# A change to a kernel

A Trainium2 kernel in raw Bass. Each change is traced through the code before it is run; then its result is given, and at the end why.

## The inputs

From the reference program:

~~~python
kernel_name = 'mk_early_fusion_embed_d1_tok_img768_r4_867a82'
~~~

The reference program's inputs, by name, type and shape:

~~~text
x: float32 [32, 3, 96, 96]
x_txt: int32 [32, 128]
L0_tok_stem_w: float32 [96, 3, 4, 4]
L0_tok_stem_b: float32 [96]
L0_tok_bn1_g: float32 [96]
L0_tok_bn1_b: float32 [96]
L0_tok_bn1_m: float32 [96]
L0_tok_bn1_v: float32 [96]
L0_tok_off_w: float32 [32, 96, 4, 4]
L0_tok_off_b: float32 [32]
L0_tok_dcn_w: float32 [192, 96, 4, 4]
L0_tok_dcn_b: float32 [192]
L0_tok_bn2_g: float32 [192]
L0_tok_bn2_b: float32 [192]
L0_tok_bn2_m: float32 [192]
L0_tok_bn2_v: float32 [192]
L0_txt_weight: float32 [50257, 192]
L0_attn_Wq: float32 [192, 192]
L0_attn_bq: float32 [192]
L0_attn_Wk: float32 [192, 192]
L0_attn_bk: float32 [192]
L0_attn_Wv: float32 [192, 192]
L0_attn_bv: float32 [192]
L0_attn_Wo: float32 [192, 192]
L0_attn_bo: float32 [192]
L0_ffn_w1: float32 [512, 192, 16]
L0_ffn_w2: float32 [192, 512, 16]
~~~

## The kernel

This version passes the check below. Parts that the changes do not touch are left out, as marked.

~~~python
from contextlib import ExitStack
import concourse.bass as bass
from concourse import mybir
ALU = mybir.AluOpType
ACT = mybir.ActivationFunctionType
F32 = mybir.dt.float32
F32R = mybir.dt.float32r
BF16 = mybir.dt.bfloat16
I32 = mybir.dt.int32
AX_X = mybir.AxisListType.X
P = 128
B = 32
D = 192
# ... lines 14 to 16 left out
TAPS = K * K
HS = 24
PIX = HS * HS
HO = 6
VIS = HO * HO
TXT = 128
TOK = VIS + TXT
ROWS = TOK // 2
PAIRS = B // 2
# ... lines 26 to 31 left out
PIXC = ROWC * HS
NPIXC = -(-HS // ROWC)
PADPIX = NPIXC * PIXC
LASTPIX = PIX - (NPIXC - 1) * PIXC
# ... lines 36 to 46 left out
VT = B * VIS // P
OT = ALL // P
class Step:
    def __init__(self, engine, sem, base=0):
        self.engine, self.sem, self.base, self.n = engine, sem, base, 0
    def mark(self, ins):
        ins.then_inc(self.sem, 1)
        self.n += 1
        return self.n
    def after(self, n):
        self.engine.wait_ge(self.sem, self.base + n)
    def run(self, ins):
        self.after(self.mark(ins))
def memories(nc, stack):
    def sb(name, shape, dt=F32):
        return stack.enter_context(nc.sbuf_tensor(name, shape, dt))
    def ps(name, shape):
        return stack.enter_context(nc.psum_tensor(name, shape, F32))
    def sem(name):
        return stack.enter_context(nc.semaphore(name))
# ... lines 67 to 78 left out
        sb, ps, sem = memories(nc, stack)
        self.pix_neg = sb("pixel_neg", [P, NPIXC + 1])
        self.ident = front.ident
        self.rows = sb("deform_rows", [P, 2, D])
# ... lines 83 to 112 left out
class Text:
    GROUP = 4
    PACED = 12
    CHUNKS = B // GROUP
    STEPS = 3 + GROUP + 1 + GROUP + 1
    def __init__(self, nc, stack, txt_scr, table, room):
        sb, ps, sem = memories(nc, stack)
        self.txt_scr, self.table = txt_scr, table
# ... lines 121 to 126 left out
        self.idx_in, self.emb_in = sem("text_index_in"), [sem(f"text_in{c}") for c in range(self.CHUNKS)]
        self.step, self.ready = sem("text_step"), sem("text_ready")
        self.out = [sem(f"text_out{u}") for u in range(2)]
    def form(self, nc, dve, c):
# ... lines 131 to 147 left out
        nc.vector.tensor_tensor(q, e, q, ALU.add).then_inc(self.ready, 1)
    def gather(self, pool, b):
        pool.indirect_dma_start(self.emb[:, b, :], None, self.table,
                                bass.IndirectOffsetOnAxis(self.idx[:, b:b + 1], 0)).then_inc(self.emb_in[b // self.GROUP], 16)
    def store(self, engine, c):
        engine.wait_ge(self.ready, c + 1)
# ... lines 154 to 156 left out
def fold_norms(nc, dve, s, pow_done, vec, std, inv, half, shift):
# ... lines 158 to 160 left out
    dve.wait_ge(pow_done, 1)
# ... lines 162 to 169 left out
def stem_phase(nc, c, patches, stem_w, vec_in, ident_in, inv, shift, hT_all, by_pixel, room, pixel_out, pix_scr, text, txt_idx):
    UP = P // 2
    K1 = PATCH + 1
    with ExitStack() as stack:
        sb, ps, sem = memories(nc, stack)
# ... lines 175 to 180 left out
        ident = sb("stem_identity", [P, P])
        turned = ps("stem_turned", [P, 512])
# ... lines 183 to 193 left out
        block = stack.enter_context(nc.Block())
        @block.sync
        def _(sp):
# ... lines 197 to 200 left out
            sp.dma_start(ident[:], ident_in).then_inc(vectors_in, 16)
            def load(p, u):
                for i in range(2):
                    sp.dma_start(patch[u][UP * i:UP * i + PATCH, 0:PIX],
                                 patches[:, bass.ds(2 * p + i, 1), :].rearrange("p b n -> p (b n)")
                                 ).then_inc(patch_in[u], 16)
# ... lines 207 to 218 left out
            for p in range(PAIRS - RING):
                turn(p // RING, p % RING)
                for dst, src, done in c.loads[p:p + 1] if p < c.FIRST else ():
                    sp.dma_start(dst, src).then_inc(done, 16)
# ... lines 223 to 225 left out
        def _(pool):
            pool.memset(half[:, :], -0.5).then_inc(zeroed, 1)
            pool.memset(w_rows[:], 0.0).then_inc(zeroed, 1)
            pool.dma_start(text.idx[:, :], txt_idx).then_inc(text.idx_in, 16)
            pool.wait_ge(zeroed, 2)
            pool.wait_ge(bn, 1)
            pool.tensor_tensor(inv[0:C1, :], std[0:C1, :], half[0:C1, :], ALU.pow).then_inc(bn_pow, 1)
            pool.wait_ge(text.idx_in, 16)
            for p in range(text.PACED):
                pool.wait_ge(pix_done, 2 * p + 2)
                text.gather(pool, p)
        @block.vector
        def _(dve):
# ... lines 239 to 248 left out
            nc.vector.tensor_copy(w[:, 0:C1], turned[:, 0:C1]).then_inc(w_ready, 1)
            nc.vector.tensor_copy(w[:, C1:P], turned[:, 0:P - C1]).then_inc(w_ready, 1)
            def pair(t, u):
                p = RING * t + u
                for i in range(2):
                    dve.wait_ge(chan_read, 2 * p + i + 1)
                    y = hT_all[0:C1, bass.ds((2 * p + i) * PIX, PIX)]
                    nc.vector.scalar_tensor_tensor(y, y, SLOPE, y, ALU.mult, ALU.max).then_inc(chan_ready, 1)
                for i in range(2):
                    dve.wait_ge(pix_read, 2 * p + i + 1)
                    y = by_pixel[u][0:PIXC, i, :]
                    nc.vector.scalar_tensor_tensor(y, y, SLOPE, y, ALU.mult, ALU.max).then_inc(pix_ready, 1)
            with dve.Fori(0, PAIRS // RING) as t:
                for u in range(RING):
                    pair(t, u)
        @block.tensor
        def _(pe):
            pe.wait_ge(w_scaled, 4)
            nc.tensor.transpose(turned[:, 0:C1], w_rows[0:C1].rearrange("p i k -> p (i k)"),
                                ident[0:C1, 0:C1]).then_inc(w_turned, 1)
            pe.wait_ge(w_ready, 2)
            def pair(t, u, first=False):
                p = RING * t + u
                pe.wait_ge(patch_in[u], 32 * t + 32)
                x = [patch[u][UP * i:UP * (i + 1), :] for i in range(2)]
                of = [w[UP * i:UP * (i + 1), :] for i in range(2)]
                for h in range(2):
                    for i in range(2):
                        if h == 0 and not first:
                            pe.wait_ge(chan_read, 2 * p + i - 1)
                        last = nc.tensor.matmul(chan[:, i, h, 0:PIX // 2], of[i],
                                                x[i][:, h * PIX // 2:(h + 1) * PIX // 2], start=True, stop=True)
                        if h == 1:
                            last.then_inc(chan_done, 1)
                for part in range(NPIXC):
                    for i in range(2):
                        if part == 0 and not first:
                            pe.wait_ge(pix_read, 2 * p + i - 1)
                        last = nc.tensor.matmul(pix[0:PIXC, i, part * C1:(part + 1) * C1],
                                                x[i][:, part * PIXC:(part + 1) * PIXC],
                                                of[i][:, 0:C1], start=True, stop=True)
                        if part == NPIXC - 1:
                            last.then_inc(pix_done, 1)
            for u in range(RING):
                pair(0, u, u == 0)
            with pe.Fori(1, PAIRS // RING) as t:
                for u in range(RING):
                    pair(t, u)
        @block.scalar
        def _(act):
            def pair(t, u, first=False):
                p = RING * t + u
                for i in range(2):
                    act.wait_ge(chan_done, 2 * p + i + 1)
                    y = hT_all[0:C1, bass.ds((2 * p + i) * PIX, PIX)].rearrange("p (h n) -> p h n", h=2)
                    nc.scalar.activation(y, chan[0:C1, i, :, 0:PIX // 2], ACT.Copy).then_inc(chan_read, 1)
                for i in range(2):
                    act.wait_ge(pix_done, 2 * p + i + 1)
                    if i == 0 and not first:
                        act.wait_ge(pixel_out[u], 32 * t)
                    nc.scalar.activation(by_pixel[u][0:PIXC, i, :], pix[0:PIXC, i, 0:NPIXC * C1],
                                         ACT.Copy).then_inc(pix_read, 1)
            for u in range(RING):
                pair(0, u, True)
            with act.Fori(1, PAIRS // RING) as t:
                for u in range(RING):
                    pair(t, u)
def offset_phase(nc, c, inv, shift, hT_all, pixel_out, room, pos_scr, text, chunks):
# ... lines 317 to 319 left out
    with ExitStack() as stack:
        sb, ps, sem = memories(nc, stack)
# ... lines 322 to 325 left out
        pos = room[:, 0:GI * VIS]
# ... lines 327 to 333 left out
        block = stack.enter_context(nc.Block())
        @block.sync
        def _(sp):
            for n in chunks:
                text.store(sp, n)
            sp.wait_ge(pos_ready, 1)
            for g in range(NG):
                sp.dma_start(pos_scr[g * GI:(g + 1) * GI, :].rearrange("b (c n) -> c b n", n=VIS),
                             pos[g * C2:(g + 1) * C2, :].rearrange("c (b n) -> c b n", n=VIS)).then_inc(pos_out, 16)
# ... lines 343 to 348 stand in the diff
                act.dma_start(dst, src).then_inc(done, 16)
            act.wait_ge(c.attend_in, c.attend_count)
            for raw, high, low in zip(c.raw, c.high, c.low):
                nc.scalar.activation(high[:], raw[:, 0:2, :], ACT.Copy).then_inc(w_high, 1)
                nc.scalar.activation(low[:, 1, :], raw[:, 2, :], ACT.Copy).then_inc(w_high, 1)
        @block.gpsimd
        def _(pool):
            pool.memset(ones[:], 1.0).then_inc(ones_set, 1)
            pool.wait_ge(ones_set, 1)
            pool.memset(c.ones_row[D1:P, :], 1.0).then_inc(ones_set, 1)
            for b in range(text.PACED, 2 * text.PACED):
                text.gather(pool, b)
        @block.tensor
        def _(pe):
            pe.wait_ge(c.offset_in, 64)
            taps = hT_all[0:C1, :].rearrange("p (b i r j s) -> p r s b i j", b=B, i=HO, r=K, j=HO, s=K)
            for kk in range(TAPS):
                for g in range(NG):
                    last = nc.tensor.matmul(acc[g * C2:(g + 1) * C2, 0:GI * VIS], w[0:C1, kk, :],
                                            taps[:, kk // K, kk % K, g * GI:(g + 1) * GI],
                                            start=(kk == 0), stop=(kk == TAPS - 1))
            last.then_inc(conv_done, 1)
            pe.wait_ge(ones_set, 1)
            pe.wait_ge(diag_ready, 4)
            for j in range(4):
                last = nc.tensor.matmul(spread[:, j * C1:(j + 1) * C1], ones[0:C1, :], diag[0:C1, j, :],
                                        start=True, stop=True)
            last.then_inc(spread_ready, 1)
        @block.vector
        def _(dve):
            dve.wait_ge(c.offset_in, 64)
            for j in range(4):
                of = (inv, shift)[j // 2]
                nc.vector.tensor_scalar(diag[0:C1, j, :], c.ident[0:C1, 0:C1], of[0:C1, j % 2 + 1:j % 2 + 2], None,
                                        ALU.mult).then_inc(diag_ready, 1)
            for n in chunks:
                text.form(nc, dve, n)
# ... lines 386 to 398 left out
            nc.vector.scalar_tensor_tensor(pos[:, :], acc[:, 0:GI * VIS], bias[:, 0:1], base[:, :],
                                           ALU.add, ALU.add).then_inc(pos_ready, 1)
            dve.wait_ge(spread_ready, 1)
            nc.vector.tensor_copy(c.rows[:], spread[:, 0:2 * D].rearrange("p (j d) -> p j d", j=2)
                                  ).then_inc(rows_ready, 1)
            dve.wait_ge(rows_ready, 1)
def sample_phase(nc, c, front, spare, pos_scr, pix_scr, samp_all, text, chunks):
    S2 = SAMPLES // 2
    with ExitStack() as stack:
        sb, ps, sem = memories(nc, stack)
        neg = c.pix_neg
        pos = [front.room[:, u * 2 * SAMPLES:(u + 1) * 2 * SAMPLES] for u in range(2)]
        h = [y[:].rearrange("p a n -> p (a n)")[:, 0:NPIXC * C1] for y in (front.x, front.xn)]
# ... lines 412 to 423 left out
        block = stack.enter_context(nc.Block())
        @block.sync
        def _(sp):
            def load(b, u):
                sp.dma_start(pos[u][0:PIXC, :], pos_scr[bass.ds(b, 1), :].rearrange("a n -> (a n)")
                             .partition_broadcast(PIXC)).then_inc(pos_in[u], 16)
            for u in range(2):
                load(u, u)
            for n in chunks:
                text.store(sp, n)
            with sp.Fori(1, B // 2) as t:
                for u in range(2):
                    sp.wait_ge(dist, 2 * t + u - 1)
                    load(2 * t + u, u)
        @block.gpsimd
        def _(pool):
            def load(b, u):
                pool.dma_start(h[u][0:PIXC, :], pix_scr[bass.ds(b, 1), :, :].rearrange("b p n -> p (b n)")
                               ).then_inc(h_in[u], 16)
            for u in range(2):
                load(u, u)
            for b in range(2 * text.PACED, B):
                text.gather(pool, b)
            with pool.Fori(1, B // 2) as t:
                for u in range(2):
                    pool.wait_ge(product, 2 * t + u - 1)
                    load(2 * t + u, u)
        @block.vector
        def _(dve):
            def weigh(t, u, first):
                s = Step(dve, clipped, 2 * (2 * t + u))
                dve.wait_ge(dist, 2 * t + u + 1)
                s.mark(nc.vector.tensor_scalar(hx[u][0:PIXC, :], hx[u][0:PIXC, :], 1.0, 1.0, ALU.min, ALU.subtract))
                s.run(nc.vector.tensor_scalar(dy[u][0:PIXC], dy[u][0:PIXC], 1.0, 1.0, ALU.min, ALU.subtract))
                if not first:
                    dve.wait_ge(product, 2 * t + u - 1)
                nc.vector.tensor_tensor(wt[0:PIXC, u], dy[u][0:PIXC],
                                        hx[u][0:PIXC, :].rearrange("p (a n) -> p a n", a=1)
                                        .to_broadcast([PIXC, NPIXC, SAMPLES]), ALU.mult).then_inc(weights, 1)
            for n in chunks:
                text.form(nc, dve, n)
            for u in range(2):
                weigh(0, u, True)
            with dve.Fori(1, B // 2) as t:
                for u in range(2):
                    weigh(t, u, False)
        @block.scalar
        def _(act):
# ... lines 472 to 482 left out
            def store(t, u):
                act.wait_ge(product, 2 * t + u + 1)
                nc.scalar.activation(
                    samp_all[0:C1, :, bass.ds((2 * t + u) * VIS, VIS)],
                    acc[0:C1, u, :, 0:S2].rearrange("p h (k n) -> p h k n", n=VIS), ACT.Copy).then_inc(stored, 1)
            distances(0, 0, True)
            distances(0, 1, True)
            with act.Fori(1, B // 2) as t:
# ... lines 491 to 495 left out
        @block.tensor
        def _(pe):
            def image(t, u, first):
                pe.wait_ge(h_in[u], 16 * t + 16)
                pe.wait_ge(weights, 2 * t + u + 1)
                if not first:
                    pe.wait_ge(stored, 2 * t + u - 1)
                for half in range(2):
                    for part in range(NPIXC):
                        rows = PIXC if part < NPIXC - 1 else LASTPIX
                        last = nc.tensor.matmul(acc[0:C1, u, half, 0:S2], h[u][0:rows, part * C1:(part + 1) * C1],
                                                wt[0:rows, u, part, half * S2:(half + 1) * S2],
                                                start=(part == 0), stop=(part == NPIXC - 1))
                last.then_inc(product, 1)
            for u in range(2):
                image(0, u, True)
# ... lines 512 to 518 stand in the diff
        acc = ps("deform_acc", [P, 4, 512])
# ... lines 520 to 537 stand in the diff
            for t in range(VT):
                if t >= 4:
                    pe.wait_ge(step, 3 * (t - 4) + 1)
                for kk in range(TAPS):
                    last = nc.tensor.matmul(acc[:, t % 4, 0:D], samp_all[0:C1, kk, t * P:(t + 1) * P],
                                            w[0:C1, kk, :], start=(kk == 0), stop=(kk == TAPS - 1))
                last.then_inc(product, 1)
        @block.vector
        def _(dve):
            rows = c.rows
            s = Step(dve, step)
            for t in range(VT):
                dve.wait_ge(product, t + 1)
                y = tok[:, t, :]
                s.run(nc.vector.tensor_tensor(y, acc[:, t % 4, 0:D], rows[:, 0, :], ALU.mult))
                s.run(nc.vector.tensor_tensor(y, y, rows[:, 1, :], ALU.add))
                s.run(nc.vector.scalar_tensor_tensor(y, y, SLOPE, y, ALU.mult, ALU.max))
# ... lines 555 to 560 stand in the diff
    s.after(4)
    dve.sem_inc(held, 1)
    for n in range(4):
        last = s.mark(nc.vector.bn_aggr(mv[0:ROWS, n, :], stats[0:ROWS, n, :]))
    s.after(last)
    s.mark(nc.vector.tensor_scalar(ve[0:ROWS, :], mv[0:ROWS, :, 1], EPS, None, ALU.add))
def layer_rest(nc, dve, s, pow_done, pow_count, x, xn, mv, ve, rstd, tmp):
    s.n = LN_VAR
    dve.wait_ge(pow_done, pow_count)
    s.run(nc.vector.tensor_tensor(tmp[0:ROWS, :], rstd[0:ROWS, :], rstd[0:ROWS, :], ALU.mult))
    s.run(nc.vector.tensor_tensor(tmp[0:ROWS, :], tmp[0:ROWS, :], ve[0:ROWS, :], ALU.mult))
    s.run(nc.vector.tensor_scalar(tmp[0:ROWS, :], tmp[0:ROWS, :], -0.5, 1.5, ALU.mult, ALU.add))
    s.run(nc.vector.tensor_tensor(rstd[0:ROWS, :], rstd[0:ROWS, :], tmp[0:ROWS, :], ALU.mult))
    for n in range(4):
        last = nc.vector.tensor_scalar(xn[0:ROWS, n, 0:D], x[0:ROWS, n, :], mv[0:ROWS, n, 0:1],
                                       rstd[0:ROWS, n:n + 1], ALU.subtract, ALU.mult)
        if n < 3:
            s.mark(last)
# ... lines 579 to 584 stand in the diff
    def __init__(self, nc, stack):
        sb, ps, sem = memories(nc, stack)
        self.room = sb("spline_front", [P, self.ROOM])
        self.n, self.t, self.a, self.b = (self.room[:, k * 4 * HID:(k + 1) * 4 * HID] for k in range(4))
        self.ident = sb("identity_all", [P, P])
        self.x = sb("spline1_x", [P, 4, D])
        self.xn = sb("spline1_xn", [P, 4, 2 * D0])
        self.stats, self.mv = sb("spline1_stats", [P, 4, 6]), sb("spline1_mv", [P, 4, 2])
        self.ve, self.rstd, self.tmp, self.minus_half = (sb(f"spline1_{k}", [P, 4]) for k in ("ve", "rstd", "tmp", "half"))
        self.bias1, self.bias2, self.fold = sb("spline1_offset", [P, self.S1]), sb("spline2_offset", [P, 4]), sb("spline_fold", [P, 3])
# ... lines 595 to 600 stand in the diff
            sem(f"spline_{k}") for k in ("s_ready", "n_ready", "fold_ready", "t_ready"))
        self.a2_ready, self.b_ready, self.b2_ready = (sem(f"spline_{k}") for k in ("a2_ready", "b_ready", "b2_ready"))
        self.outer_ready, self.inner_ready, self.v_ready = (sem(f"spline_{k}") for k in ("outer", "inner", "v_ready"))
# ... lines 604 to 607 left out
    def numbers(self, pool):
        pool.memset(self.minus_half[:, :], -0.5).then_inc(self.half_set, 1)
        for n, v in enumerate((-6.0, -4.0, -2.0)):
            pool.memset(self.fold[:, n:n + 1], v).then_inc(self.fold_set, 1)
    def load(self, engine, h_scr, t):
        engine.dma_start(self.x[0:ROWS], h_scr[bass.ds(t * PT, PT), :].rearrange("(n p) d -> p n d", p=ROWS)
                         ).then_inc(self.x_in, 16)
    def power(self, pool, t):
        pool.wait_ge(self.ln, LN_STEPS * t + LN_VAR)
        pool.tensor_tensor(self.rstd[0:ROWS, :], self.ve[0:ROWS, :], self.minus_half[0:ROWS, :], ALU.pow
                           ).then_inc(self.pow_done, 1)
    def double(self, pool, t):
# ... lines 620 to 625 stand in the diff
    def norm_out(self, nc, dve, t, first=False):
        if not first:
            dve.wait_ge(self.xT_ready, t)
        layer_rest(nc, dve, Step(dve, self.ln, LN_STEPS * t), self.pow_done, t + 1, self.x, self.xn, self.mv, self.ve,
                   self.rstd, self.tmp).then_inc(self.xn_ready, 1)
    def turn(self, nc, pe, xT, t, first=False):
        pe.wait_ge(self.xn_ready, t + 1)
# ... lines 633 to 635 left out
        for i in range(2):
            for n in range(4):
                last = nc.tensor.transpose(xT[:, i, n * ROWS:(n + 1) * ROWS],
                                           self.xn[0:ROWS, n, i * D0:(i + 1) * D0], self.ident[0:ROWS, 0:ROWS])
# ... lines 640 to 676 left out
def attend_phase(nc, c, front, a, vis_scr, txt_scr, h_scr, w_raw, w1_in, total_scr, rec_scr):
# ... lines 678 to 684 left out
    with ExitStack() as stack:
        sb, ps, sem = memories(nc, stack)
        (wqh, wkh, wvh), (wql, wkl, wvl) = c.high, c.low
        wo, wo_in = sb("attend_wo", [P, HG, D]), sem("attend_wo_in")
        ident, piecer, maskr = c.ident, c.piecer, c.maskr
        pickr, minus_low, xe = c.pickr, c.minus_low, c.xe
        minus_half = sb("attend_half", [P, 4])
        x = [sb(f"attend_x{u}", [P, 4, D]) for u in range(2)]
        resid = [sb(f"attend_resid{u}", [P, 4, D]) for u in range(2)]
        xn = sb("attend_xn", [P, 4, D])
        stats, mv = sb("attend_stats", [P, 4, 6]), sb("attend_mv", [P, 4, 2])
        ve, rstd, tmp = (sb(f"attend_{k}", [P, 4]) for k in ("ve", "rstd", "tmp"))
        xh, xl, xr = (sb(f"attend_x_{k}", [P, PT], F32R) for k in ("high", "low", "rest"))
# ... lines 698 to 705 left out
        total = [c.rows[:, i, 0:PART] for i in range(2)]
# ... lines 707 to 713 left out
        dve_held, pe_held = sem("attend_dve_held"), sem("attend_pe_held")
        half_set = sem("attend_half_set")
        zeros_set = sem("attend_zeros")
        x_high = sem("attend_x_high")
        x_in = [sem(f"attend_x_in{u}") for u in range(2)]
        resid_in = [sem(f"attend_resid_in{u}") for u in range(2)]
        ln, pow_done, xn_ready = sem("attend_ln"), sem("attend_pow"), sem("attend_xn_ready")
        filled = [sem(f"spare_filled{i}") for i in range(2)]
# ... lines 722 to 730 left out
        block = stack.enter_context(nc.Block())
# ... lines 732 to 737 left out
        def use(t, k):
            n = len(START["X"] + START["Q"] + START["K"] + START["V"]) // 2 - k % 2 + NX // 2 * t + k // 2
            if isinstance(t, int):
                n += t == 0 and k < Y[k % 2]
                past = [j for j in range(NX) if j not in Y] if t == PAIRS else SKIPPED if t == PAIRS - 1 else []
                n -= sum(j < k and j % 2 == k % 2 for j in past)
                n -= sum(j % 2 == k % 2 for j in SKIPPED) if t == PAIRS else 0
# ... lines 745 to 767 stand in the diff
                sp.wait_ge(mix_ready, 2 * t + i + 1)
                sp.dma_start(total_scr[i], mixed[i][DH:P:32, :]).then_inc(total_out[i], 16)
# ... lines 770 to 777 left out
            def inverses_in(t, i):
                sp.wait_ge(rec_out[i], 16 * t + 16)
                for j in range(4):
                    sp.dma_start(spread[i][32 * j:32 * j + 32, :],
# ... lines 782 to 788 stand in the diff
                    sums_out(t, i)
                    sums_in(t, i)
# ... lines 791 to 802 left out
                leave(sp, PAIRS - 2 + u, u)
            for u in range(2):
# ... lines 805 to 811 stand in the diff
                pool.memset(va[u][:, :, :, 0:DH], 0.0).then_inc(zeros_set, 1)
                pool.memset(va[u][:, :, :, DH:32], 1.0).then_inc(zeros_set, 1)
# ... lines 814 to 823 stand in the diff
                front.power(pool, t)
                front.double(pool, t)
        @block.vector
# ... lines 827 to 840 stand in the diff
                dve.wait_ge(by_query, 4 * a + q + 1)
                nc.vector.tensor_reduce(mx[0:ROWS, n, 2 * h:2 * h + 2, 0:HG],
# ... lines 843 to 847 left out
            def low(at, count, dst, high, factor):
                bank, c = at
                cols = dst.shape[-1]
                dve.wait_ge(split, count)
                nc.vector.scalar_tensor_tensor(dst, high.bitcast(F32), factor, xb[:, bank, 0:cols], ALU.mult,
                                               ALU.add).then_inc(emptied[bank], 1)
            def low_x(t, i, at):
                bank, c = at
                dve.wait_ge(x_high, 3 * t + (1, 3)[i])
                dst, high = ((xl, xh), (xr, xr))[i]
                rows, to = ((slice(0, D0), slice(0, D0)), (slice(0, D1), slice(D1, P)))[i]
                nc.vector.tensor_tensor(dst[to, :], xb[rows, bank, 0:PT], high[rows, :].bitcast(F32),
# ... lines 860 to 873 left out
            def residual(tt, u, i, at):
                bank, c = at
                dve.wait_ge(filled[bank], c + 1)
                dve.wait_ge(resid_in[u], 48 * tt + 48)
                if i == 0 and not (isinstance(tt, int) and tt == 0):
# ... lines 879 to 884 left out
            def pair(tt, u, first=False, more=True, more2=True):
                t = 2 * tt + u
                last = isinstance(t, int) and t == PAIRS - 1
                spline = isinstance(t, int) and t == PAIRS - 2
                v = 1 - u
                splits = SPLIT0 + SPLITS * t
                for i in range(2):
# ... lines 892 to 895 left out
                    if i == 1 and more2:
                        norm_in(tt + 1, u)
                    if i == 1 and spline:
                        front.norm_in(nc, dve, 0)
# ... lines 900 to 917 left out
                    if i == 1 and more2:
                        norm_out(tt + 1, u, use(t, X[1]))
                    if i == 1 and spline:
                        front.norm_out(nc, dve, 0, True)
                    if i == 0 and more:
                        low_q(v, 2, use(t, Q[2]), splits + 3)
                    if i == 0 or more:
                        low_max(use(t, MAX[i]), splits + (8 if i == 1 else 4 if more else 1))
# ... lines 926 to 933 stand in the diff
                low_q(0, g, start(START["Q"][g]), g + 1)
            for g in range(HG):
# ... lines 936 to 940 left out
            norm_in(0, 1)
            norm_out(0, 1, start(START["X"][1]))
            pair(0, 0, first=True)
            pair(0, 1)
            with dve.Fori(1, PAIRS // 2 - 1) as tt:
                for u in range(2):
                    pair(tt, u)
            pair(PAIRS // 2 - 1, 0, more2=False)
            pair(PAIRS // 2 - 1, 1, more=False, more2=False)
            n, t, a, b = (y[:, 0:front.S1 * PT] for y in (front.n, front.t, front.a, front.b))
            front.norm_in(nc, dve, 1)
            weigh(PAIRS - 1, 0)
            front.norm_out(nc, dve, 1)
# ... lines 954 to 961 left out
        @block.scalar
        def _(act):
            def turned(i, at):
                bank, c = at
                rows = (D0, D1)[i]
                act.wait_ge(filled[bank], c + 1)
                for dst in ((xh,), (xr, xe))[i]:
                    nc.scalar.activation(dst[0:rows, :], xb[0:rows, bank, 0:PT], ACT.Copy).then_inc(x_high, 1)
            def high(dst, at):
                bank, c = at
                act.wait_ge(filled[bank], c + 1)
                nc.scalar.activation(dst, xb[:, bank, 0:dst.shape[-1]], ACT.Copy).then_inc(split, 1)
            def values(u, i, at):
                bank, c = at
                act.wait_ge(filled[bank], c + 1)
# ... lines 977 to 979 left out
            def mix_out(a, i, at, first):
                bank, c = at
                act.wait_ge(filled[bank], c + 1)
# ... lines 983 to 991 left out
            def pair(tt, u, first=False, more=True, more2=True):
                t = 2 * tt + u
                v = 1 - u
                last = isinstance(t, int) and t == PAIRS - 1
                for i in range(2):
                    expo(2 * t + i, 0)
                    if i == 0:
                        load(act, resid[u], resid_in[u], t)
                        if last:
                            act.wait_ge(front.xn_ready, 1)
                            act.wait_ge(h_out[1], 16)
                            front.load(act, h_scr, 1)
                        if more:
# ... lines 1005 to 1011 stand in the diff
                        act.wait_ge(front.fold_set, 3)
                        act.wait_ge(front.xT_ready, 1)
                        front.positions(nc, act, sc, front.t, 0)
                    elif isinstance(t, int) and t == PAIRS - 3:
                        act.wait_ge(h_out[0], 16)
                        front.load(act, h_scr, 0)
# ... lines 1018 to 1034 left out
            for i in range(2):
                turned(i, start(START["X"][i]))
# ... lines 1037 to 1044 left out
            pair(0, 0, first=True)
            pair(0, 1)
            with act.Fori(1, PAIRS // 2 - 2) as tt:
                for u in range(2):
                    pair(tt, u)
            for u in range(2):
                pair(PAIRS // 2 - 2, u, more2=u == 0)
            pair(PAIRS // 2 - 1, 0, more2=False)
            pair(PAIRS // 2 - 1, 1, more=False, more2=False)
# ... lines 1054 to 1059 left out
        @block.tensor
        def _(pe):
            pe.wait_ge(zeros_set, 5)
            def claim(at):
                bank, c = at
                if not (isinstance(c, int) and c == 0):
                    pe.wait_ge(emptied[bank], c)
                return bank
            def read(*at):
                for bank, c in at:
# ... lines 1070 to 1082 stand in the diff
                y, c = xb[:, bank, 0:PT], slice(g * P, (g + 1) * P)
                nc.tensor.matmul(y, high[:, 0, c], xh[:], start=True, stop=False)
                nc.tensor.matmul(y, high[:, 0, c], xl[:], start=False, stop=False)
                nc.tensor.matmul(y, low[:, 0, c], xh[:], start=False, stop=False)
                nc.tensor.matmul(y, high[:, 1, c], xr[:], start=False, stop=False)
                nc.tensor.matmul(y, low[0:D1 + 2, 1, c], xe[0:D1 + 2, :], start=False,
                                 stop=True).then_inc(filled[bank], 1)
            def values(i, at):
# ... lines 1091 to 1099 left out
                last.then_inc(filled[bank], 1)
            def queries_scores(a, u, i, q, first=False):
# ... lines 1102 to 1104 left out
                for g in range(HG):
                    for k in (k1[u], k2[u]):
                        for j in range(2):
                            r = slice(64 * h + 32 * j, 64 * h + 32 * j + 32)
                            nc.tensor.matmul(sc[0:ROWS, j, g * TOK:(g + 1) * TOK],
                                             q1[u][r, g, i * TOK + n * ROWS:i * TOK + (n + 1) * ROWS],
                                             k[r, g, i * TOK:(i + 1) * TOK],
                                             start=(g == 0 and k is k1[u]), stop=False)
# ... lines 1113 to 1123 left out
            def keys_scores(a, u, i, c, most, first=False):
                if not (first and c == 0):
                    pe.wait_ge(exped, 2 * a + c)
                for g in range(HG):
                    for k in (k1[u], k2[u]):
                        for j in range(4):
                            r = slice(32 * j, 32 * j + 32)
                            nc.tensor.matmul(tp[0:ROWS, j, g * TOK:(g + 1) * TOK],
                                             k[r, g, i * TOK + c * ROWS:i * TOK + (c + 1) * ROWS],
                                             q1[u][r, g, i * TOK:(i + 1) * TOK],
                                             start=(g == 0 and k is k1[u]), stop=False)
# ... lines 1135 to 1143 left out
            def turn_max(a, at):
                bank = claim(at)
                pe.wait_ge(doubled, a + 1)
                for n in range(2):
                    last = nc.tensor.transpose(xb[:, bank, n * ROWS:(n + 1) * ROWS],
                                               mx[0:ROWS, n, :, :].rearrange("p j g -> p (j g)"),
                                               ident[0:ROWS, 0:ROWS])
                last.then_inc(filled[bank], 1)
            def mix(a, u, i, c, at):
# ... lines 1153 to 1160 left out
                if c == 1:
                    last.then_inc(filled[bank], 1)
            def project_out(a, i, at):
# ... lines 1164 to 1170 left out
                last.then_inc(filled[bank], 1)
# ... lines 1172 to 1179 left out
            def pair(tt, u, first=False, more=True):
# ... lines 1181 to 1250 left out
def spline_phase(nc, front, a, h_scr, hid_scr, out, w_raw, w1_in):
# ... lines 1252 to 1263 left out
    with ExitStack() as stack:
        sb, ps, sem = memories(nc, stack)
# ... lines 1266 to 1281 left out
        bias2, x, xn = front.bias2, front.x, front.xn
# ... lines 1283 to 1294 left out
        xn_ready, twice, xT_ready = front.xn_ready, front.twice, front.xT_ready
# ... lines 1296 to 1304 left out
        block = stack.enter_context(nc.Block())
        @block.sync
        def _(sp):
            def reload(t):
                sp.wait_ge(xn_ready, t)
                front.load(sp, h_scr, t)
            def leave(t):
                for m in range(MC):
                    sp.wait_ge(emptied, MC * t + m + 1)
                    sp.dma_start(hid_scr[:, m, bass.ds(t * PT, PT)], hid[m][:]).then_inc(hid_out[m], 16)
            def load_x(q, u):
                sp.dma_start(x2[u], hid_scr[:, :, bass.ds(q * P, P)]).then_inc(x2_in[u], 16)
            def load_h(q, u):
                sp.dma_start(h[u], h_scr[bass.ds(q * P, P), :]).then_inc(h_in[u], 16)
# ... lines 1319 to 1329 left out
            sp.wait_ge(xn_ready, PAIRS)
# ... lines 1331 to 1339 left out
            def move_h(q, u, more=True):
                sp.wait_ge(y_ready, q + 1)
                sp.dma_start(out[bass.ds(q * P, P), :], y[u]).then_inc(y_out[u], 16)
# ... lines 1343 to 1364 left out
        def _(pool):
            with pool.Fori(2, PAIRS) as t:
                front.power(pool, t)
                front.double(pool, t)
        @block.vector
        def _(dve):
# ... lines 1371 to 1388 left out
            def take2(q, u, i):
# ... lines 1390 to 1392 left out
                for dst, n, v in ((f_high[i], n_[u][:, 0:SPLIT], v_high[u][:].bitcast(F32)),
                                  (f_low[i], n_[u][:, 0:SPLIT], v_low[u][:].bitcast(F32)),
                                  (f_rest[i], n_[u][:, SPLIT:C2_], b_[u][:, SPLIT:C2_])):
                    nc.vector.scalar_tensor_tensor(dst[:], n, MAGIC + i, v, ALU.is_equal, ALU.mult).then_inc(f_ready, 1)
# ... lines 1397 to 1469 left out
        def _(act):
# ... lines 1471 to 1563 left out
        def _(pe):
# ... lines 1565 to 1611 left out
            with pe.Fori(1, PAIRS - 2) as k:
# ... lines 1613 to 1617 left out
            with pe.Fori(1, OT // 2) as tt:
# ... lines 1619 to 1621 left out
def program(nc, a, out):
    def scratch(name, *shape):
        return nc.dram_tensor(name, shape, F32, kind="Internal").ap()
    txt_scr = scratch("txt_scr", B * TXT, D)
    pos_scr = scratch("pos_scr", B, 2 * SAMPLES)
    pix_scr = scratch("pix_scr", B, PIXC, NPIXC * C1)
    vis_scr = scratch("vis_scr", B * VIS, D)
    h_scr = scratch("h_scr", ALL, D)
    hid_scr = scratch("hid_scr", P, HID // P, ALL)
    with ExitStack() as stack:
        sb, ps, sem = memories(nc, stack)
        w1_in = sem("spline1_w_in")
        front = SplineFront(nc, stack)
        with ExitStack() as early:
# ... lines 1636 to 1638 left out
            w_dcn = flat[:, 0:TAPS * D].rearrange("p (k d) -> p k d", d=D)
            text = Text(nc, early, txt_scr, a["table"], flat[:, TAPS * D:])
            c.more = ((w_dcn[0:C1], a["dcn_w"], c.dcn_in),)
            tokens(nc, c, text, w_dcn, a, front, pos_scr, pix_scr, vis_scr)
            attend_phase(nc, c, front, a, vis_scr, txt_scr, h_scr, w_raw, w1_in, scratch("total_scr", 2, 4, HG * TOK),
                         scratch("rec_scr", 2, 4, HG * TOK))
        spline_phase(nc, front, a, h_scr, hid_scr, out.rearrange("b n d -> (b n) d"), w_raw, w1_in)
def tokens(nc, c, text, w_dcn, a, front, pos_scr, pix_scr, vis_scr):
    room = front.room
    with ExitStack() as outer:
        sb = memories(nc, outer)[0]
        inv, shift = sb("norm_scale", [P, 3]), sb("norm_shift", [P, 3])
        with ExitStack() as stack:
# ... lines 1652 to 1657 left out
            stem_phase(nc, c, a["patches"], a["stem_w"], a["norm_vec"], a["identity"], inv, shift, hT_all,
                       by_pixel, room[:, RING * n:], pixel_out, pix_scr, text, a["txt_idx"])
            offset_phase(nc, c, inv, shift, hT_all, pixel_out, room[:, RING * (n + PADPIX):], pos_scr, text, (0,))
        with ExitStack() as stack:
# ... lines 1662 to 1668 stand in the diff
    def rep(*v):
        v = np.stack([np.asarray(x) for x in v])
        return np.broadcast_to(v[None], (P,) + v.shape)
# ... lines 1672 to 1678 left out
    def chunks(w):
# ... lines 1680 to 1685 left out
    def biased(w, b):
        r = chunks(w)
# ... lines 1688 to 1692 left out
    to = np.arange(32)[:, None, None] + 32 * np.arange(3)[:, None]
# ... lines 1694 to 1708 left out
    return {
# ... lines 1710 to 1730 left out
        "off_grid": np.tile(grid.reshape(2 * TAPS, VIS), (4, 8)),
# ... lines 1732 to 1745 left out
~~~

## The check

Each version is built for the chip and then run in the instruction-level simulator with its race detector on. The run must end, and the outputs must be finite and agree with the reference within bounds. A version can fail by a data race, a semaphore race, a deadlock, NaN or inf, wrong values, a read of memory that it has not written, or a refusal by the build. The simulator fills memory that was never written with NaN and refuses most reads of bytes that still belong to an earlier tile. The race detector takes semaphore waits and drains, with what follows from them, as order. Queue order serves between TensorE's matmuls and transposes, except in the row-tile case below; on another engine it does not order a compute instruction's write after an earlier compute instruction's read, whatever the distance. It also counts as data races, when nothing orders them, two engines on one PSUM bank and 32-partition quadrant, reads included; two matmuls from different row tiles of one tiling mode into one bank and quadrant; and two Pool instructions in which different Q7 cores both read or both write the same 16 partitions, the cores being counted from each operand's start partition. A wait on an engine's compute instruction covers its earlier compute instructions. Most reads of SBUF or PSUM bytes last written under another tensor's name are refused, padding included.

## Change 1, to the kernel above

~~~diff
--- before.py
+++ after.py
@@ -343,6 +343,8 @@
             for u in range(RING):
                 sp.wait_ge(pixel_out[u], 32 * (PAIRS // RING))
             sp.wait_ge(pos_out, 16 * NG)
+            for n in chunks:
+                sp.wait_ge(text.out[n % 2], 16)
         @block.scalar
         def _(act):
             for dst, src, done in c.loads[c.FIRST:]:
@@ -512,7 +514,7 @@
             with pe.Fori(1, B // 2) as t:
                 for u in range(2):
                     image(t, u, False)
-def deform_phase(nc, c, w, samp_all, vis_scr, text, chunks):
+def deform_phase(nc, c, front, w, samp_all, vis_scr, text, chunks):
     with ExitStack() as stack:
         sb, ps, sem = memories(nc, stack)
         tok = sb("deform_tokens", [P, VT, D])
@@ -520,18 +522,25 @@
         product = sem("deform_product")
         step = sem("deform_step")
         tok_ready = sem("deform_ready")
-        tok_out = sem("deform_out")
+        tok_out, first_out = sem("deform_out"), sem("deform_first_out")
         block = stack.enter_context(nc.Block())
         @block.sync
         def _(sp):
             for t in range(VT):
                 sp.wait_ge(tok_ready, t + 1)
-                sp.dma_start(vis_scr[t * P:(t + 1) * P, :], tok[:, t, :]).then_inc(tok_out, 16)
+                sp.dma_start(vis_scr[t * P:(t + 1) * P, :], tok[:, t, :]).then_inc(tok_out if t else first_out, 16)
+                if t == 1:
+                    sp.wait_ge(first_out, 16)
+                    front.first_load(sp, vis_scr, text.txt_scr)
                 if t < len(chunks):
                     text.store(sp, chunks[t])
-            sp.wait_ge(tok_out, 16 * VT)
+            sp.wait_ge(tok_out, 16 * (VT - 1))
             for u in range(2):
                 sp.wait_ge(text.out[u], 16 * (text.CHUNKS // 2))
+        @block.gpsimd
+        def _(pool):
+            front.numbers(pool)
+            front.first_power(pool)
         @block.tensor
         def _(pe):
             pe.wait_ge(c.dcn_in, 16)
@@ -555,6 +564,10 @@
                 dve.sem_inc(tok_ready, 1)
                 if t < len(chunks):
                     text.form(nc, dve, chunks[t])
+                if t == 5:
+                    front.first_norm_in(nc, dve)
+                if t == 6:
+                    front.first_norm_out(nc, dve)
 def layer_stats(nc, dve, s, held, x, stats, mv, ve):
     for n in range(4):
         s.mark(nc.vector.bn_stats(stats[0:ROWS, n, :], x[0:ROWS, n, :]))
@@ -579,6 +592,14 @@
     return last
 LN_VAR = 9
 LN_STEPS = 16
+def pair_rows(engine, vis_scr, txt_scr, dst, done, t):
+    b, rest = bass.ds(2 * t, 2), ROWS - VIS
+    vis = vis_scr.rearrange("(b v) d -> v b d", v=VIS)
+    txt = txt_scr.rearrange("(b v) d -> v b d", v=TXT)
+    even, odd = dst[:, 0:4:2, :], dst[:, 1:4:2, :]
+    engine.dma_start(even[0:VIS], vis[:, b, :]).then_inc(done, 16)
+    engine.dma_start(even[VIS:ROWS], txt[0:rest, b, :]).then_inc(done, 16)
+    engine.dma_start(odd[0:ROWS], txt[rest:TXT, b, :]).then_inc(done, 16)
 class SplineFront:
     S1 = 6
     ROOM = 4 * 4 * HID
@@ -595,6 +616,8 @@
         self.dve_held, self.pool_held = sem("spline1_dve_held"), sem("spline1_pool_held")
         self.const_in, self.half_set, self.fold_set = sem("spline_const_in"), sem("spline1_half_set"), sem("spline_fold_set")
         self.x_in = sem("spline1_x_in")
+        self.first_in, self.first_ln, self.first_pow, self.first_held, self.first_ready = (
+            sem(f"first_{k}") for k in ("in", "ln", "pow", "held", "ready"))
         self.ln, self.pow_done, self.xn_ready, self.twice = (sem(f"spline1_{k}") for k in ("ln", "pow", "xn_ready", "twice"))
         self.xT_ready = sem("spline1_xT_ready")
         self.s_ready, self.n_ready, self.fold_ready, self.t_ready = (
@@ -620,6 +643,19 @@
         pool.wait_ge(self.xn_ready, t + 1)
         pool.sem_inc(self.pool_held, 1)
         pool.tensor_copy(self.xn[0:ROWS, :, D:2 * D0], self.xn[0:ROWS, :, D0:D]).then_inc(self.twice, 1)
+    def first_load(self, engine, vis_scr, txt_scr):
+        pair_rows(engine, vis_scr, txt_scr, self.x, self.first_in, 0)
+    def first_power(self, pool):
+        pool.wait_ge(self.half_set, 1)
+        pool.wait_ge(self.first_ln, LN_VAR)
+        pool.tensor_tensor(self.rstd[0:ROWS, :], self.ve[0:ROWS, :], self.minus_half[0:ROWS, :], ALU.pow
+                           ).then_inc(self.first_pow, 1)
+    def first_norm_in(self, nc, dve):
+        dve.wait_ge(self.first_in, 48)
+        layer_stats(nc, dve, Step(dve, self.first_ln), self.first_held, self.x, self.stats, self.mv, self.ve)
+    def first_norm_out(self, nc, dve):
+        layer_rest(nc, dve, Step(dve, self.first_ln), self.first_pow, 1, self.x, self.xn, self.mv, self.ve,
+                   self.rstd, self.tmp).then_inc(self.first_ready, 1)
     def norm_in(self, nc, dve, t):
         dve.wait_ge(self.x_in, 16 * t + 16)
         layer_stats(nc, dve, Step(dve, self.ln, LN_STEPS * t), self.dve_held, self.x, self.stats, self.mv, self.ve)
@@ -745,23 +781,15 @@
             return k % 2, n
         def start(k):
             return k % 2, k // 2
-        vis = vis_scr.rearrange("(b v) d -> v b d", v=VIS)
-        txt = txt_scr.rearrange("(b v) d -> v b d", v=TXT)
         def load(engine, dst, done, t):
-            b = bass.ds(2 * t, 2)
-            rest = ROWS - VIS
-            even, odd = dst[:, 0:4:2, :], dst[:, 1:4:2, :]
-            engine.dma_start(even[0:VIS], vis[:, b, :]).then_inc(done, 16)
-            engine.dma_start(even[VIS:ROWS], txt[0:rest, b, :]).then_inc(done, 16)
-            engine.dma_start(odd[0:ROWS], txt[rest:TXT, b, :]).then_inc(done, 16)
+            pair_rows(engine, vis_scr, txt_scr, dst, done, t)
         def leave(engine, t, u):
             engine.wait_ge(h_ready, 2 * t + 2)
             engine.dma_start(h_scr[bass.ds(t * PT, PT), :].rearrange("(n p) d -> p n d", p=ROWS),
                              h2[u][0:ROWS]).then_inc(h_out[u], 16)
         @block.sync
         def _(sp):
-            for u in range(2):
-                load(sp, x[u], x_in[u], u)
+            load(sp, x[1], x_in[1], 1)
             sp.dma_start(wo[:], a["wo"]).then_inc(wo_in, 16)
             sp.dma_start(w_raw[:], a["w1"].rearrange("p i (h r) o -> p (i h) (r o)", h=2)).then_inc(w1_in, 16)
             def sums_out(t, i):
@@ -782,7 +810,6 @@
                                  rec_scr[i, j:j + 1, :].rearrange("a n -> (a n)").partition_broadcast(32)
                                  ).then_inc(spread_in[i], 16)
             front.consts(sp, a)
-            sp.wait_ge(xn_ready, 1)
             load(sp, x[0], x_in[0], 2)
             with sp.Fori(0, PAIRS - 1) as t:
                 for i in range(2):
@@ -805,7 +832,6 @@
                 sp.wait_ge(h_out[u], 16 * (PAIRS // 2))
         @block.gpsimd
         def _(pool):
-            front.numbers(pool)
             pool.memset(minus_half[:, :], -0.5).then_inc(half_set, 1)
             pool.memset(mx[:], 0.0).then_inc(zeros_set, 1)
             for u in range(2):
@@ -814,10 +840,10 @@
             pool.wait_ge(half_set, 1)
             pool.wait_ge(zeros_set, 5)
             def pair(t):
-                pool.wait_ge(ln, LN_STEPS * t + LN_VAR)
+                pool.wait_ge(ln, LN_STEPS * (t - 1) + LN_VAR)
                 pool.tensor_tensor(rstd[0:ROWS, :], ve[0:ROWS, :], minus_half[0:ROWS, :], ALU.pow).then_inc(pow_done, 1)
-            pair(0)
-            with pool.Fori(1, PAIRS) as t:
+            pair(1)
+            with pool.Fori(2, PAIRS) as t:
                 pair(t)
             pool.wait_ge(front.half_set, 1)
             for t in range(2):
@@ -827,14 +853,13 @@
         def _(dve):
             dve.wait_ge(zeros_set, 5)
             def norm_in(tt, u):
-                dve.wait_ge(x_in[u], 48 * tt + 48)
-                layer_stats(nc, dve, Step(dve, ln, LN_STEPS * (2 * tt + u)), dve_held, x[u], stats, mv, ve)
+                dve.wait_ge(x_in[u], 48 * tt + 48 * u)
+                layer_stats(nc, dve, Step(dve, ln, LN_STEPS * (2 * tt + u - 1)), dve_held, x[u], stats, mv, ve)
             def norm_out(tt, u, turned):
                 t = 2 * tt + u
-                if turned is not None:
-                    bank, c = turned
-                    dve.wait_ge(filled[bank], c + 1)
-                layer_rest(nc, dve, Step(dve, ln, LN_STEPS * t), pow_done, t + 1, x[u], xn, mv, ve, rstd,
+                bank, c = turned
+                dve.wait_ge(filled[bank], c + 1)
+                layer_rest(nc, dve, Step(dve, ln, LN_STEPS * (t - 1)), pow_done, t, x[u], xn, mv, ve, rstd,
                            tmp).then_inc(xn_ready, 1)
             def maximum(a, q):
                 n, h = divmod(q, 2)
@@ -926,8 +951,6 @@
                     if i == 0 and more:
                         for g in range(HG):
                             low_k(v, g, use(t, K_[g]), splits + 5 + g)
-            norm_in(0, 0)
-            norm_out(0, 0, None)
             for j in range(2):
                 low_x(0, j, start(START["X"][j]))
             for g in range(HG):
@@ -1005,7 +1028,7 @@
                             for j in range(2):
                                 turned(j, use(t, X[j]))
                     elif more2:
-                        act.wait_ge(xn_ready, t + 2)
+                        act.wait_ge(xn_ready, t + 1)
                         load(act, x[v], x_in[v], t + 3)
                     elif last:
                         act.wait_ge(front.const_in, 32)
@@ -1070,13 +1093,15 @@
                     pe.wait_ge(emptied[bank], c + 1)
             def turn_x(t, i, at):
                 d, rows = ((0, D0), (D0, D1))[i]
-                if i == 0:
-                    pe.wait_ge(xn_ready, t + 1)
+                first = isinstance(t, int) and t == 0
+                if i == 0 and not first:
+                    pe.wait_ge(xn_ready, t)
+                y = front.xn if first else xn
                 bank = claim(at)
                 pe.sem_inc(pe_held, 1)
                 for n in range(4):
                     last = nc.tensor.transpose(xb[0:rows, bank, n * ROWS:(n + 1) * ROWS],
-                                               xn[0:ROWS, n, d:d + rows], ident[0:ROWS, 0:ROWS])
+                                               y[0:ROWS, n, d:d + rows], ident[0:ROWS, 0:ROWS])
                 last.then_inc(filled[bank], 1)
             def project(high, low, g, at):
                 bank = claim(at)
@@ -1662,7 +1687,7 @@
             sb, ps, sem = memories(nc, stack)
             samp_all = sb("samples", [P, TAPS, B * VIS])
             sample_phase(nc, c, front, text.spare, pos_scr, pix_scr, samp_all, text, (1,))
-            deform_phase(nc, c, w_dcn, samp_all, vis_scr, text, range(2, text.CHUNKS))
+            deform_phase(nc, c, front, w_dcn, samp_all, vis_scr, text, range(2, text.CHUNKS))
 def layouts(i):
     import numpy as np
     f32 = np.float32
~~~

### Trace

1. The hunks in order.
- Offset phase, sync: adds a wait on `text.out[n % 2]` for 16, with chunks (0,).
- Deform phase: takes `front`; the t = 0 store counts on the new `first_out`, the rest on `tok_out`, whose end wait becomes 16*(VT-1).
- Deform sync at t == 1: waits `first_out`, then `front.first_load`. A Pool block is added with `numbers` and `first_power`. DVE runs `first_norm_in` at t == 5 and `first_norm_out` at t == 6.
- `pair_rows` is lifted out of the attend `load`. SplineFront gains five semaphores and four methods on x, xn, stats, mv, ve, rstd and tmp.
- Attend: the pair 0 load, `front.numbers`, pool `pair(0)` and the DVE norm of pair 0 go. Counts on `ln`, `pow_done`, `xn_ready` and `x_in[0]` shift by one pair. `turn_x(0)` reads `front.xn`.
- The caller passes `front`.

2. Sources of `first_load`. With t = 0, b is images 0 and 1, VIS = 36, ROWS = 82 and rest = 46. The visual read takes vis_scr rows 0 to 71. Tile t = 0 wrote rows 0 to 127, and `sp.wait_ge(first_out, 16)` stands on that one DMA, so its full 16 is needed. The Trainium skill's DMA page says that the full increment means landed data and that queue order does not; this wait meets that rule.
The text read takes txt_scr rows 0 to 255, images 0 and 1. A chunk is GROUP = 4 images, so chunk 0 holds them. Could its store still be in flight? The new offset wait asks for 16 on `text.out[0]`. The body of `Text.store` is left out, but the end wait of 16*(CHUNKS // 2) = 64 over 4 chunks per semaphore fits 16 each. Only chunk 0 has been stored by then, so no other increment can meet the wait.

3. Destination coverage. `even[0:36]` and `even[36:82]` fill n = 0 and 2; `odd[0:82]` takes txt[46:128], 82 rows, for n = 1 and 3. All four n of partitions 0 to 81 are written, under the name spline1_x, before `bn_stats` reads `x[0:ROWS, n, :]`. DVE waits `first_in` for 48, three DMAs of 16, the semaphore's only users.

4. Old users of front.x and front.xn. The sample phase views them as h[0] and h[1]. Their DMAs are waited by PE through `h_in[u]`, and PE's reads end in `product`, which ACT's `store` waits. The deform block opens after that block closes. Deform's printed lines use tok, acc, rows, samp_all and w; none touches x or xn. The text buffers lie in `flat`, whose definition is left out.

5. Counts of the first norm, from base 0. Four `bn_stats` marks give 4 and `s.after(4)` waits; four `bn_aggr` marks give 8, waited; the ve add gives 9. Pool waits `first_ln` for LN_VAR = 9 and `half_set` for 1, then writes rstd and raises `first_pow`. `layer_rest` sets s.n = 9, waits `first_pow` for 1, runs 10 to 13 and marks 14 to 16; the fourth xn write raises `first_ready`. Each instruction carries one increment. Pool's wait on 9 also orders ve for its own read.

6. Can deform hang? VT = 1152/128 = 9, chunks 2 to 7. SP at t = 0 stores tile 0 and chunk 2, which DVE forms right after its first `tok_ready`. SP at t = 1 needs `tok_ready` 2, then `first_out`, which depends on nothing later. DVE at t = 5 waits for loads issued at SP's t = 1. SP's chunk 2 store needs only `ready` 3. Pool waits on DVE's t = 5 work, and DVE at t = 6 waits on Pool. No cycle. `tok_out` receives t = 1 to 8, eight DMAs, 128 = 16*(9-1).

7. Is `front.xn` complete before attend's PE reads it, though nobody waits `first_ready`? After t == 6, DVE runs t = 7 and 8, and each `s.run` waits on a later DVE instruction's `step`. At t = 8 the last such wait is for 27. A wait on an engine's compute instruction covers its earlier compute instructions, so the xn writes precede DVE's last `tok_ready`; SP waits for 9 of those, and the block closes after that. The PE read is ordered.

8. Moved `front.numbers`. minus_half and the fold columns are front tensors, written once. Attend still waits `front.half_set` 1 on Pool and `front.fold_set` 3 on ACT; both counts are met once. The attend memset of its own `minus_half` stays, with its `half_set` wait. All these Pool operands start at partition 0, so a core keeps its own partitions.

9. Attend DVE and Pool. `norm_in(0, 1)`: `x_in[1]` for 48, from SP's load of pair 1; base 16*0; Pool `pair(1)` waits ln for 9; `norm_out(0, 1)` waits `pow_done` for 1 and gives `xn_ready` = 1. `norm_in(1, 0)`, pair 2: `x_in[0]` for 48, exactly SP's pair 2 load; base 16, Pool waits 25, `pow_done` 2. Pair 15: base 16*14 = 224, Pool waits 233, `pow_done` 15, and the loop 2 to 15 after `pair(1)` gives 15.

10. Dropped `sp.wait_ge(xn_ready, 1)`. It protected pair 0's data in x[0]; x[0] now first holds pair 2, so nothing earlier reads it. ACT reloads: at t = 0 it waits `xn_ready` 1, pair 1 normed, and fills x[1] with pair 3. At t = 1 it waits 2, pair 2 normed, and fills x[0] with pair 4. At a middle t = 6 it waits 7, pair 7 normed, and loads pair 9 into x[1]. Each semaphore batch is consumed before the next is issued.

11. PE. `turn_x(0, ...)` has first true, and its columns 0:D0 and D0:D lie in the 0:D range that `first_norm_out` wrote. Pair t ≥ 1 waits `xn_ready` t, the count after pair t. Operands are fp32 SBUF tensors starting at partition 0, as the old xn did. The rest of PE's `pair` is left out.

12. Later overwrite of `front.xn`. `front.norm_out(nc, dve, 0, True)` has no `xT_ready` wait. Does PE's early read order before it? `norm_out(0, 1, start(START["X"][1]))` waits on `filled` for the second pair 0 transpose group, which follows the first on PE. DVE thus has both reads behind it. front.x is reloaded by ACT at pair 13, while its last early reader was `bn_stats` (and the xn scaling) in deform, covered as in step 7. The attend `xn` write at pair 1 no longer conflicts with any read.

13. Resources. No SBUF or PSUM tensor is added.

14. Weighing. No fault was followed to a failure. The riskiest access is PE's read of `front.xn` in attend with no wait on `first_ready`; DVE's `s.run` waits at t = 7 and 8, before the deform block closes, settle it. Next is the text read in `first_load`, held by the added `text.out` wait. The forecast is that the version passes.

Verdict before the run: it passes the check (chance of passing: 87 in 100).

### Result

The version passed the check. It also gave the right result on a Trainium2 chip.

## Why change 1 passed

A near version failed with a semaphore race:

~~~text
SemaphoreRace: SP (I-1285) waits for semaphore $189 deform_out >= 16, which can be met by SP (I-1279) (incremented it to 16) and also by SP (I-1283) (incremented it to 32): on hardware the wait may pass after either.
~~~

From that version to this one:

~~~diff
--- before.py
+++ after.py
@@ -344,4 +344,6 @@
                 sp.wait_ge(pixel_out[u], 32 * (PAIRS // RING))
             sp.wait_ge(pos_out, 16 * NG)
+            for n in chunks:
+                sp.wait_ge(text.out[n % 2], 16)
         @block.scalar
         def _(act):
@@ -521,5 +523,5 @@
         step = sem("deform_step")
         tok_ready = sem("deform_ready")
-        tok_out = sem("deform_out")
+        tok_out, first_out = sem("deform_out"), sem("deform_first_out")
         block = stack.enter_context(nc.Block())
         @block.sync
@@ -527,12 +529,11 @@
             for t in range(VT):
                 sp.wait_ge(tok_ready, t + 1)
-                sp.dma_start(vis_scr[t * P:(t + 1) * P, :], tok[:, t, :]).then_inc(tok_out, 16)
+                sp.dma_start(vis_scr[t * P:(t + 1) * P, :], tok[:, t, :]).then_inc(tok_out if t else first_out, 16)
                 if t == 1:
-                    sp.wait_ge(tok_out, 16)
-                    sp.wait_ge(text.out[0], 16)
+                    sp.wait_ge(first_out, 16)
                     front.first_load(sp, vis_scr, text.txt_scr)
                 if t < len(chunks):
                     text.store(sp, chunks[t])
-            sp.wait_ge(tok_out, 16 * VT)
+            sp.wait_ge(tok_out, 16 * (VT - 1))
             for u in range(2):
                 sp.wait_ge(text.out[u], 16 * (text.CHUNKS // 2))
~~~

`front.first_load` reads `vis_scr` rows 0 to 71 (tile 0) and `txt_scr` rows 0 to 255 (chunk 0) while SP has younger stores in flight. Each wait must be one that no younger store in flight can meet.

In the near version the stores of t = 0 and t = 1 both incremented `tok_out`, and `sp.wait_ge(tok_out, 16)` followed the second. The message says that: `deform_out >= 16` can be met by I-1279 or I-1283. The DMA skill page has the rule: DMAs on one queue need not complete in order, and two in flight on one semaphore let early increments fill the count. Here `tok_out if t else first_out` leaves `first_out` to the t = 0 store alone, and the final count becomes `16 * (VT - 1)` = 128.

The near version's `sp.wait_ge(text.out[0], 16)` stood after chunk 2's store, issued at t = 0. Chunks 0 and 2 likely share that semaphore, as `text.out[n % 2]` suggests; the body of `store` is left out and the message does not name this pair. The wait now ends the offset phase, when only chunk 0 has been stored.

PE's read of `front.xn` has no wait on `first_ready`; later `s.run` waits, SP's wait for `tok_ready` 9 and the block's end order it.

The trace in hindsight. Step 2 decided it: `first_out` "stands on that one DMA", and only chunk 0 has been stored at the `text.out` wait. Step 7 closed the other real risk, the unwaited `front.xn`. Recounted: VT = 9, 9 * 3 = 27 steps, 8 * 16 = 128 on `tok_out`, `first_ln` 9 then 16, pair 15 at base 224 with Pool waiting 233, `pow_done` 15, six new semaphores.

Step 2 rested on the left-out body of `Text.store`, step 4 on the unseen definition of `flat`, step 11 on PE's unseen `pair`, and step 13 left the semaphore total open. The pass settles all of these for the simulator, and the build settles the total; the chip run gave the right result.

To carry over. When a consumer is moved in among a stream of DMA stores, list every DMA that can be in flight on the awaited semaphore; unless the wait takes the total of them all, the early store needs its own semaphore, or its wait must stand before the next store on that semaphore is issued, or that next store's increments must otherwise be ordered after the early store's.
